# A change to a kernel

A Trainium2 kernel in raw Bass. Each change is traced through the code before it is run; then its result is given, and at the end why.

## The inputs

From the reference program:

~~~python
kernel_name = 'mk_macaron_d1_jaxref_r8_b32a26'
_drawn_inputs = setup_inputs
def setup_inputs(seed: int=0):
    np.random.seed(seed)
    _w = jnp.asarray
    def _L0_attn_setup():
        import jax, jax.numpy as jnp
        import numpy as np
        D_MODEL = 256
        N_HEADS = 16
        HEAD_DIM = D_MODEL // N_HEADS
        ROPE_THETA = 10000.0
        BATCH = 2
        SEQ_LEN = 256
        def _apply_rope(x):
            S = x.shape[2]
            inv_freq = 1.0 / ROPE_THETA ** (jnp.arange(0, HEAD_DIM, 2, dtype=jnp.float32) / HEAD_DIM)
            t = jnp.arange(S, dtype=jnp.float32)
            freqs = jnp.outer(t, inv_freq)
            cos = jnp.cos(freqs)
            sin = jnp.sin(freqs)
            x1 = x[..., 0::2]
            x2 = x[..., 1::2]
            rot = jnp.stack([x1 * cos - x2 * sin, x1 * sin + x2 * cos], axis=-1)
            return rot.reshape(x.shape)
        key = jax.random.key(seed)
        ks = jax.random.split(key, 5)
        scale = 1.0 / np.sqrt(D_MODEL)
        x = jax.random.normal(ks[0], (BATCH, SEQ_LEN, D_MODEL), dtype=jnp.float32)
        Wq = jax.random.normal(ks[1], (D_MODEL, D_MODEL), dtype=jnp.float32) * scale
        Wk = jax.random.normal(ks[2], (D_MODEL, D_MODEL), dtype=jnp.float32) * scale
        Wv = jax.random.normal(ks[3], (D_MODEL, D_MODEL), dtype=jnp.float32) * scale
        Wo = jax.random.normal(ks[4], (D_MODEL, D_MODEL), dtype=jnp.float32) * scale
        return {'x': x, 'Wq': Wq, 'Wk': Wk, 'Wv': Wv, 'Wo': Wo}
    _L0_attn_in = _L0_attn_setup()
    def _L0_ffn_setup():
        import jax, jax.numpy as jnp
        import numpy as np
        EPS = 1e-08
        def _bit_quant(w):
            scale = jnp.maximum(jnp.mean(jnp.abs(w)), EPS)
            w_ternary = jnp.clip(jnp.round(w / scale), -1.0, 1.0)
            return w + jax.lax.stop_gradient(w_ternary - w)
        key = jax.random.key(seed)
        k = jax.random.split(key, 5)
        emb, dff = (256, 1024)
        B, S = (4, 256)
        x = jax.random.normal(k[0], (B, S, emb), dtype=jnp.float32)
        w1 = jax.random.normal(k[1], (dff, emb), dtype=jnp.float32) * 0.02
        b1 = jax.random.normal(k[2], (dff,), dtype=jnp.float32) * 0.02
        w2 = jax.random.normal(k[3], (emb, dff), dtype=jnp.float32) * 0.02
        b2 = jax.random.normal(k[4], (emb,), dtype=jnp.float32) * 0.02
        return {'x': x, 'w1': w1, 'b1': b1, 'w2': w2, 'b2': b2}
    _L0_ffn_in = _L0_ffn_setup()
    _d = {'L0_attn_x': _L0_attn_in['x'], 'L0_attn_Wq': _L0_attn_in['Wq'], 'L0_attn_Wk': _L0_attn_in['Wk'], 'L0_attn_Wv': _L0_attn_in['Wv'], 'L0_attn_Wo': _L0_attn_in['Wo'], 'L0_ffn_w1': _L0_ffn_in['w1'], 'L0_ffn_b1': _L0_ffn_in['b1'], 'L0_ffn_w2': _L0_ffn_in['w2'], 'L0_ffn_b2': _L0_ffn_in['b2']}
    _x0 = _d['L0_attn_x']
    _d['L0_attn_x'] = jax.random.normal(jax.random.fold_in(jax.random.key(seed), 1), (16, 256, 256), dtype=_x0.dtype)
    del _x0
    return _d
def setup_inputs(seed=0):
    import zlib
    import numpy as np
    out = dict(_drawn_inputs(seed))
    spreads = {}
    factors = {'L0_attn_Wq': 8.0,
     'L0_attn_Wk': 8.0,
     'L0_attn_Wv': 8.0,
     'L0_attn_Wo': 8.0,
     'L0_ffn_b1': 8.0,
     'L0_ffn_b2': 200.0}
    for name, (base, spread) in spreads.items():
        noise = np.random.default_rng([zlib.crc32(name.encode()), seed]).standard_normal(out[name].shape)
        drawn = base * np.exp(spread * noise) if base else spread * noise
        out[name] = jnp.asarray(drawn.astype(out[name].dtype))
    for name, factor in factors.items():
        out[name] = (out[name] * factor).astype(out[name].dtype)
    return out
~~~

## The kernel

This version passes the check below. Parts that the changes do not touch are left out, as marked.

~~~python
import concourse.bass as bass
from concourse import mybir
from contextlib import ExitStack
import numpy as np
F32 = mybir.dt.float32
F32R = mybir.dt.float32r
BF16 = mybir.dt.bfloat16
ALU = mybir.AluOpType
ACT = mybir.ActivationFunctionType
AX = mybir.AxisListType
P = 128
BATCH, SEQ, D, F, HEADS = 16, 256, 256, 1024, 16
HD = D // HEADS
KC = D // P
FC = F // P
TILES = BATCH * SEQ // P
CT = 4
CHUNKS = TILES // CT
LAST = CHUNKS - 1
CN = CT * P
QT = SEQ // P
GROUPS = HEADS // 4
BY_ACT = (0, 2, 4)
BY_DVE = (1, 3, 5, 6, 7)
LN_EPS = 1e-5
QUANT_EPS = 1e-8
MASKED = -1e30
PARTS = 3
SPLIT = 6 * HD
ROWS = SPLIT + PARTS
def macaron_kernel(nc, x, w1t, b1, w2t, b2, wqk, wv, wo, rope_cos, rope_sin, out):
    ctx = ExitStack()
    with ctx:
        def sb(name, shape, dt=F32):
            return ctx.enter_context(nc.sbuf_tensor(name, shape, dt))
        def bank(name):
            return ctx.enter_context(nc.psum_tensor(name, [P, 512], F32))
        def sem(name):
            return ctx.enter_context(nc.semaphore(name))
        banks = [bank(f"bank{i}") for i in range(8)]
        scratch = nc.dram_tensor("qk_parts", (BATCH, PARTS, 4, HD, 8, SEQ), BF16, kind="Internal").ap()
        res = sb("res", [P, TILES, D])
        w1q = sb("w1q", [P, KC, F], F32R)
        w2q = sb("w2q", [P, FC, D], F32R)
        b1c = sb("b1c", [P, FC])
        b2h = sb("b2h", [P, D])
        wqk_hi, wqk_lo = sb("wqk_hi", [P, KC, 2 * D], F32R), sb("wqk_lo", [P, KC, 2 * D], F32R)
        wv_hi, wv_lo = sb("wv_hi", [P, KC, D], F32R), sb("wv_lo", [P, KC, D], F32R)
        wo_hi, wo_lo = sb("wo_hi", [P, KC, D], F32R), sb("wo_lo", [P, KC, D], F32R)
        cos_t = sb("cos_t", [P, QT, HD])
        sin_t = sb("sin_t", [P, QT, 2, HD // 2])
        ident = sb("ident", [P, P])
        ident_b = sb("ident_b", [P, P], BF16)
        mask_qk = sb("mask_qk", [P, 4, P], BF16)
# ... lines 55 to 72 left out
        bias_in, attw_in, x_in = sem("bias_in"), sem("attw_in"), sem("x_in")
# ... lines 74 to 83 left out
        def normaliser(pool, step, done, n, tiles):
            t = slice(0, tiles)
            mean_e, mean_o = stats[:, t, 1], stats[:, t, 4]
            pool.tensor_tensor(both[:, t, :], stats[:, t, 1:3], stats[:, t, 4:6], ALU.add).then_inc(step, 1)
            pool.tensor_tensor(apart[:, t], mean_e, mean_o, ALU.subtract).then_inc(step, 1)
            pool.wait_ge(step, 5 * n + 2)
            pool.tensor_tensor(apart[:, t], apart[:, t], apart[:, t], ALU.mult).then_inc(step, 1)
            pool.tensor_scalar(variance[:, t], both[:, t, 1], 4.0 / D, 4.0 * LN_EPS, ALU.mult, ALU.add).then_inc(step, 1)
            pool.tensor_scalar(mean[:, t], both[:, t, 0], 0.5, None, ALU.mult)
            pool.wait_ge(step, 5 * n + 4)
# ... lines 94 to 98 left out
        def moments(pool, n):
            pool.wait_ge(ln_stat, CT * n + CT)
            normaliser(pool, ln_mom, ln_rstd, n, CT)
        def ln_stats(c):
            for t in range(CT):
                nc.vector.bn_stats(stats[:, t, :], res[:, CT * c + t, :]).then_inc(ln_stat, 1)
        def ln_apply(dve, c, n):
            dve.wait_ge(ln_rstd, 2 * n + 2)
            for t in range(CT):
                nc.vector.tensor_scalar(xn[:, t, :], res[:, CT * c + t, :], mean[:, t:t + 1], rstd[:, t:t + 1],
                                        ALU.subtract, ALU.mult).then_inc(xn_ready, 1)
        def transpose_x(pe, n):
            pe.wait_ge(xn_ready, CT * n + CT)
            pe.wait_ge(xt_lo_s, KC * n)
            for k in range(KC):
                for t in range(CT):
                    last = nc.tensor.transpose(banks[k][:, t * P:(t + 1) * P], xn[:, t, k * P:(k + 1) * P], ident[:])
                last.then_inc(xt_ps, 1)
        def round_xt(act, n):
            for k in range(KC):
                act.wait_ge(xt_ps, KC * n + k + 1)
                nc.scalar.copy(xt_hi[:, k, :], banks[k][:]).then_inc(xt_hi_s, 1)
        def split_xt(dve, n):
            for k in range(KC):
# ... lines 123 to 139 left out
        def feed_forward(phase):
# ... lines 141 to 143 left out
            with nc.sbuf_tensor(f"g{phase}", [P, FC, CN], F32) as g, \
                    nc.sbuf_tensor(f"g_hi{phase}", [P, FC, CN], F32R) as g_hi, \
                    nc.sbuf_tensor(f"g_lo{phase}", [P, FC, CN], F32R) as g_lo, ExitStack() as staging:
                if phase == 0:
                    def st(name, shape):
                        return staging.enter_context(nc.sbuf_tensor(name, shape, F32))
# ... lines 150 to 155 left out
                def threshold(m):
                    nc.vector.wait_ge(s_mean, m + 1)
                    nc.vector.tensor_scalar(thr[:, m, 0:1], y_bank[m][:, 0:1], QUANT_EPS, 0.5, ALU.max, ALU.mult).then_inc(s_thr, 1)
                    nc.vector.wait_ge(s_thr, 2 * m + 1)
                    nc.vector.tensor_scalar(thr[:, m, 1:2], thr[:, m, 0:1], -1.0, None, ALU.mult).then_inc(s_thr, 1)
                @block.sync
                def _(sp):
                    if phase == 0:
                        def load_x(c):
                            sp.dma_start(res[:, bass.ts(c, CT), :], x[bass.ts(c, CN), :].rearrange("(t p) d -> p t d", p=P))\
                              .then_inc(x_in, 16)
                        load_x(0)
                        for k in range(2):
                            sp.dma_start(w1f[:, k, :], w1t[k * P:(k + 1) * P, :]).then_inc(w1_in[k], 16)
                        w2v = w2t.rearrange("(c p) f -> p c f", p=P)
                        for k in range(2):
                            sp.dma_start(w2f[:, 4 * k:4 * k + 4, :], w2v[:, 4 * k:4 * k + 4, :]).then_inc(w2_in, 16)
                        for _, _, full, src in att_weights:
                            sp.dma_start(full[:], src.rearrange("(c p) f -> p c f", p=P)).then_inc(attw_in, 16)
                        sp.dma_start(cos_t[:], rope_cos.rearrange("(c p) f -> p c f", p=P)).then_inc(attw_in, 16)
                        sp.dma_start(sin_t[:], rope_sin.rearrange("(c p) a f -> p c a f", p=P)).then_inc(attw_in, 16)
                        with sp.Fori(1, CHUNKS) as c:
                            sp.wait_ge(x_in, 16 * c)
                            load_x(c)
                        sp.wait_ge(attw_in, 80)
                    else:
                        with sp.Fori(0, CHUNKS) as c:
                            sp.wait_ge(y_done, CT * (base + c) + CT + 2)
                            sp.dma_start(out[bass.ts(c, CN), :].rearrange("(t p) d -> p t d", p=P), res[:, bass.ts(c, CT), :])\
                              .then_inc(out_s, 16)
                        sp.wait_ge(out_s, 16 * CHUNKS)
                @block.gpsimd
                def _(pool):
                    if phase == 0:
                        constants(pool)
                        moments(pool, 0)
                        pool.wait_ge(bias_in, 32)
                        pool.tensor_scalar(b2h[:], b2f[:], 0.5, None, ALU.mult).then_inc(b2_ready, 1)
                        pool.wait_ge(s_thr, 4)
                        for k in range(4):
                            pool.tensor_scalar(tern[1][:, k * 512:(k + 1) * 512], raw[1][:, k * 512:(k + 1) * 512],
                                               thr[:, 1, 1:2], None, ALU.is_lt).then_inc(s_low, 1)
                        pool.wait_ge(b2_ready, 1)
                    def residual(c):
                        pool.wait_ge(xn_ready, CT * (norm + c) + CT)
                        pool.tensor_tensor(res[:, bass.ts(c, CT), :], res[:, bass.ts(c, CT), :],
                                           b2h[:].unsqueeze(1).broadcast_to([P, CT, D]), ALU.add).then_inc(xb_ready, 1)
                    residual(0)
                    with pool.Fori(1, CHUNKS) as c:
                        moments(pool, c + norm)
                        residual(c)
                    if phase == 0:
                        moments(pool, CHUNKS)
                        for n, (hi, lo, full, _) in enumerate(att_weights):
                            pool.wait_ge(s_whi, n + 1)
                            pool.tensor_tensor(lo[:], full[:], hi[:].bitcast(F32), ALU.subtract).then_inc(s_wlo, 1)
                        pool.wait_ge(s_wlo, len(att_weights))
                @block.vector
                def _(dve):
                    if phase == 0:
# ... lines 216 to 222 left out
                        dve.wait_ge(s_fold, 2)
                        nc.vector.tensor_reduce(wtot[:, 0:1], wsum[:], AX.X, ALU.add).then_inc(s_tot, 1)
                        ln_apply(dve, 0, 0)
                        threshold(0)
                        for half in range(2):
                            f = slice(half * F // 2, (half + 1) * F // 2)
                            if half == 0:
                                dve.wait_ge(s_thr, 2)
                            nc.vector.tensor_scalar(w1q[:, :, f], w1f[:, :, f], thr[:, 0, 1:2], None, ALU.is_lt).then_inc(s_low1, 1)
                            dve.wait_ge(s_low1, half + 1)
                            nc.vector.scalar_tensor_tensor(w1q[:, :, f], w1f[:, :, f], thr[:, 0, 0:1], w1q[:, :, f].bitcast(F32),
                                                           ALU.is_gt, ALU.subtract).then_inc(s_quant, 1)
                            if half == 0:
                                split_xt(dve, 0)
                                dve.wait_ge(s_fold2, 4)
                                nc.vector.tensor_reduce(wtot[:, 1:2], wsum2[:], AX.X, ALU.add).then_inc(s_tot, 1)
                        threshold(1)
                    def low_part(gc, f):
                        if f in BY_ACT:
                            dve.wait_ge(ghi_act, len(BY_ACT) * gc + BY_ACT.index(f) + 1)
                        else:
                            dve.wait_ge(ghi_s, len(BY_DVE) * gc + BY_DVE.index(f) + 1)
                        nc.vector.tensor_tensor(g_lo[:, f, :], g[:, f, :], g_hi[:, f, :].bitcast(F32), ALU.subtract)\
                          .then_inc(glo_s, 1)
# ... lines 247 to 252 left out
                    def chunk(c, following):
# ... lines 254 to 259 left out
                        for f in range(FC):
                            if f in BY_DVE:
                                dve.wait_ge(g_ready, 4 + FC * gc + f + 1)
                                nc.vector.tensor_copy(g_hi[:, f, :], g[:, f, :]).then_inc(ghi_s, 1)
                            if f > 0:
                                if first and f % 2 == 1:
# ... lines 266 to 284 left out
                def _(act):
                    act.preload_act_table(ACT.Gelu)
                    if phase == 0:
                        act.sem_inc(g_ready, 4)
                        with nc.allow_non_contiguous_dma(reason="b1 is 4 KiB in all"):
                            act.dma_start(b1c[:], b1.rearrange("(c p) -> p c", p=P)).then_inc(bias_in, 16)
                        act.dma_start(b2f[:], b2.partition_broadcast(P)).then_inc(bias_in, 16)
                    def chunk(c, more):
                        gc = c + base
                        for f in range(FC):
                            act.wait_ge(h_ready, FC * gc + f + 1)
                            nc.scalar.activation(g[:, f, :], h_bank[f % 4][:], ACT.Gelu, bias=b1c[:, f:f + 1]).then_inc(g_ready, 1)
                            if f - 1 in BY_ACT:
                                act.wait_ge(g_ready, 4 + FC * gc + f)
                                nc.scalar.copy(g_hi[:, f - 1, :], g[:, f - 1, :]).then_inc(ghi_act, 1)
                        if more:
                            round_xt(act, c + norm + 1)
                    if phase == 0:
                        act.wait_ge(w2_in, 32)
                        for k in range(4):
                            nc.scalar.activation(g[:, k, :], raw[1][:, k * 512:(k + 1) * 512], ACT.Abs,
                                                 accum_out=wsum2[:, k:k + 1]).then_inc(s_fold2, 1)
                        round_xt(act, 0)
                        act.wait_ge(attw_in, 80)
                        for hi, _, full, _ in att_weights:
                            nc.scalar.copy(hi[:], full[:]).then_inc(s_whi, 1)
                        act.wait_ge(bias_in, 32)
                        act.wait_ge(s_fold2, 4)
                    with act.Fori(0, LAST) as c:
                        chunk(c, True)
                    chunk(LAST, phase == 0)
# ... lines 316 to 360 left out
        with nc.sbuf_tensor("v_all", [P, TILES, D], F32) as v_all, ExitStack() as heads:
            q6, k6 = ([heads.enter_context(nc.sbuf_tensor(f"{n}6_{p}", [ROWS, HEADS, SEQ], BF16)) for p in range(2)] for n in "qk")
            v_pad = [heads.enter_context(nc.sbuf_tensor(f"v_pad{p}", [P, QT, HEADS, 32], F32)) for p in range(2)]
# ... lines 364 to 369 left out
Q_RUNS = ((0, 0, 2), (2, 0, 3), (5, 0, 1))
K_RUNS = ((0, 0, 3), (3, 0, 1), (4, 0, 2))
LOADS = 16 * (len(Q_RUNS) + len(K_RUNS))
def load_heads(sp, scratch, q6, k6, loaded, at, par, half):
    heads = slice(8 * half, 8 * half + 8)
    for buf, qk, runs in ((q6, 0, Q_RUNS), (k6, 1, K_RUNS)):
        for slot, part, n in runs:
            sp.dma_start(buf[par][slot * HD:(slot + n) * HD, heads, :].rearrange("r h s -> r (h s)"),
                         scratch[at, part:part + n, 2 * qk + half].rearrange("a d h s -> (a d) (h s)")
                         if n == 1 else scratch[at, part:part + n, 2 * qk + half].rearrange("a d h s -> a d (h s)"))\
              .then_inc(loaded[par][half], 16)
def project(nc, sem, banks, scratch, res, v_all, wqk_hi, wqk_lo, wv_hi, wv_lo, cos_t, sin_t, ident, ident_b,
            stats, normaliser, mean, rstd, xn, xt_hi, xt_lo, q6, k6, v_pad, loaded, pad_cols, ones_rows):
    (stat_s, mom_s, rstd_s, xn_s, xt_ps, hi_s, lo_s, qk_ready, v_ready, rope_s, rot_s, top_s,
     rest_s, mid_s, low_s, parts_ps, parts_sb, stored, v_done, ones_in) = (sem("qkv_" + n) for n in (
        "stat", "mom", "rstd", "xn", "xt_ps", "hi", "lo", "qk_ready", "v_ready", "rope", "rot", "top",
        "rest", "mid", "low", "parts_ps", "parts_sb", "stored", "v_done", "ones_in"))
    xt_bank, qk_bank, v_bank, part_bank = banks[0], banks[1:3], banks[3:5], banks[5:8]
    PAIRS = BATCH // 2
    def steady(eng, body):
        for b in range(2):
            body(b, b, 0)
        with eng.Fori(1, PAIRS - 2) as i:
            for k in range(2):
                body(2 * i + k, k, i)
        for b in range(BATCH - 4, BATCH):
            body(b, b % 2, b // 2)
    def known(b, least, most):
        return not isinstance(b, int) or least <= b <= most
    with nc.sbuf_tensor("by_cos", [P, QT, 2 * D], F32) as by_cos, nc.sbuf_tensor("by_sin", [P, QT, 2 * D], F32) as by_sin, \
            nc.sbuf_tensor("rot", [P, QT, 2 * D], F32) as rot, nc.sbuf_tensor("rest", [P, QT, 2 * D], F32) as rest, \
            nc.sbuf_tensor("parts", [P, QT, PARTS, 2 * D], BF16) as parts, \
            nc.sbuf_tensor("parts_t", [P, PARTS, 4, SEQ], BF16) as parts_t, nc.Block() as block:
        xt = [(xt_hi[:, :, k * SEQ:(k + 1) * SEQ], xt_lo[:, :, k * SEQ:(k + 1) * SEQ]) for k in range(2)]
        xt_view = xt_bank[:].rearrange("p (k n) -> p k n", k=KC)
        @block.vector
        def _(dve):
            def statistics(pair):
                for t in range(CT):
                    nc.vector.bn_stats(stats[:, t, :], res[:, CT * pair + t, :]).then_inc(stat_s, 1)
            def normalise(pair):
                dve.wait_ge(rstd_s, 2 * pair)
                for t in range(CT):
                    nc.vector.tensor_scalar(xn[:, t, :], res[:, CT * pair + t, :], mean[:, t:t + 1], rstd[:, t:t + 1],
                                            ALU.subtract, ALU.mult).then_inc(xn_s, 1)
            def low_xt(b, par):
                dve.wait_ge(hi_s, b - 1)
                nc.vector.tensor_tensor(xt[par][1], xt_view, xt[par][0].bitcast(F32), ALU.subtract).then_inc(lo_s, 1)
            def take_rest(b):
                for t in range(QT):
                    dve.wait_ge(top_s, QT * b + t + 1)
                    nc.vector.tensor_tensor(rest[:, t, :], rot[:, t, :], parts[:, t, 0, :], ALU.subtract).then_inc(rest_s, 1)
            def rotate(b):
                for t in range(QT):
                    dve.wait_ge(qk_ready, QT * b + t + 1)
                    nc.vector.tensor_tensor(by_cos[:, t, :].rearrange("p (a d h) -> p a d h", a=4, h=8),
                                            qk_bank[t][:].rearrange("p (a d h) -> p a d h", a=4, h=8),
                                            cos_t[:, t, :].unsqueeze(1).unsqueeze(3).broadcast_to([P, 4, HD, 8]), ALU.mult)
                    q = qk_bank[t][:].rearrange("p (a d e h) -> p a d e h", a=4, e=2, h=8)
                    s = by_sin[:, t, :].rearrange("p (a d e h) -> p a d e h", a=4, e=2, h=8)
                    for e in range(2):
                        last = nc.vector.tensor_tensor(s[:, :, :, e, :], q[:, :, :, 1 - e, :],
                                                       sin_t[:, t, e, :].unsqueeze(1).unsqueeze(3).broadcast_to([P, 4, HD // 2, 8]),
                                                       ALU.mult)
                    last.then_inc(rope_s, 1)
            def body(b, par, pair):
                if known(b, 1, BATCH):
                    take_rest(b - 1)
                if known(b, 1, BATCH - 2):
                    low_xt(b + 1, 1 - par)
                rotate(b)
                if par == 0 and known(b, 0, BATCH - 4):
                    normalise(pair + 1)
                if par == 1 and known(b, 0, BATCH - 5):
                    statistics(pair + 2)
            statistics(1)
            steady(dve, body)
            take_rest(BATCH - 1)
        @block.gpsimd
        def _(pool):
            def moments(pair):
                pool.wait_ge(stat_s, CT * pair)
                normaliser(pool, mom_s, rstd_s, pair - 1, CT)
            def low(b):
                for t in range(QT):
                    pool.wait_ge(mid_s, QT * b + t + 1)
                    pool.tensor_tensor(parts[:, t, 2, :], rest[:, t, :], parts[:, t, 1, :], ALU.subtract).then_inc(low_s, 1)
            def body(b, par, pair):
                if known(b, 1, BATCH):
                    low(b - 1)
                for t in range(QT):
                    pool.wait_ge(rope_s, QT * b + t + 1)
                    pool.tensor_tensor(rot[:, t, :], by_cos[:, t, :], by_sin[:, t, :], ALU.add).then_inc(rot_s, 1)
                if par == 1 and known(b, 0, BATCH - 5):
                    moments(pair + 2)
            moments(1)
            steady(pool, body)
            low(BATCH - 1)
        @block.scalar
        def _(act):
            def round_xt(b, par):
                act.wait_ge(xt_ps, b - 1)
                nc.scalar.copy(xt[par][0], xt_view).then_inc(hi_s, 1)
            def middle(b):
                for t in range(QT):
                    act.wait_ge(rest_s, QT * b + t + 1)
                    nc.scalar.copy(parts[:, t, 1, :], rest[:, t, :]).then_inc(mid_s, 1)
            def evacuate(b):
                act.wait_ge(stored, 16 * b)
                for j in range(PARTS):
                    act.wait_ge(parts_ps, PARTS * b + j + 1)
                    nc.scalar.copy(parts_t[:, j, :, :].rearrange("p a s -> p (a s)"), part_bank[j][:].bitcast(BF16))\
                      .then_inc(parts_sb, 1)
            def body(b, par, pair):
                if known(b, 1, BATCH - 2):
                    round_xt(b + 1, 1 - par)
                if known(b, 1, BATCH):
                    middle(b - 1)
                for t in range(QT):
                    act.wait_ge(v_ready, QT * b + t + 1)
                    nc.scalar.copy(v_all[:, QT * b + t, :], v_bank[t][:, 0:D]).then_inc(v_done, 1)
                if known(b, 1, BATCH):
                    evacuate(b - 1)
                for t in range(QT):
                    act.wait_ge(rot_s, QT * b + t + 1)
                    nc.scalar.copy(parts[:, t, 0, :], rot[:, t, :]).then_inc(top_s, 1)
            for p in range(2):
                nc.scalar.copy(v_pad[p][:, :, :, HD:2 * HD],
                               pad_cols[:].unsqueeze(1).unsqueeze(1).broadcast_to([P, QT, HEADS, HD]))
            steady(act, body)
            middle(BATCH - 1)
            evacuate(BATCH - 1)
        @block.tensor
        def _(pe):
            def transpose_x(b, par):
                pe.wait_ge(xn_s, 2 * (b - par))
                if known(b, 3, BATCH):
                    pe.wait_ge(lo_s, b - 2)
                for k in range(KC):
                    for t in range(QT):
                        last = nc.tensor.transpose(xt_bank[:, k * SEQ + t * P:k * SEQ + (t + 1) * P],
                                                   xn[:, QT * par + t, k * P:(k + 1) * P], ident[:])
                last.then_inc(xt_ps, 1)
            def transpose_parts(b):
                for j in range(PARTS):
                    pe.wait_ge((top_s, mid_s, low_s)[j], QT * b + QT)
                    if known(b, 1, BATCH):
                        pe.wait_ge(parts_sb, PARTS * (b - 1) + j + 1)
                    view = part_bank[j][:].bitcast(BF16).rearrange("p (a s) -> p a s", a=4)
                    for t in range(QT):
                        for a in range(4):
                            last = nc.tensor.transpose(view[:, a, t * P:(t + 1) * P], parts[:, t, j, a * P:(a + 1) * P], ident_b[:])
                    last.then_inc(parts_ps, 1)
            passes = [(k, a, w) for a, w in ((0, 0), (0, 1), (1, 0)) for k in range(KC)]
            def body(b, par, pair):
                if known(b, 2, BATCH - 2):
                    transpose_x(b + 1, 1 - par)
                if known(b, 2, BATCH):
                    pe.wait_ge(hi_s, b - 1)
                    pe.wait_ge(lo_s, b - 1)
                for t in range(QT):
                    for o, w_hi, w_lo, ready, used in ((qk_bank[t][:], wqk_hi, wqk_lo, qk_ready, rope_s),
                                                       (v_bank[t][:, 0:D], wv_hi, wv_lo, v_ready, v_done)):
                        if known(b, 1, BATCH):
                            pe.wait_ge(used, QT * b - QT + t + 1)
                        for n, (k, a, w) in enumerate(passes):
                            last = nc.tensor.matmul(o, xt[par][a][:, k, t * P:(t + 1) * P], (w_hi, w_lo)[w][:, k, :],
                                                    start=n == 0, stop=n == len(passes) - 1)
                        last.then_inc(ready, 1)
                if isinstance(b, int) and b == 1:
                    transpose_x(2, 0)
                if known(b, 1, BATCH):
                    transpose_parts(b - 1)
            steady(pe, body)
            transpose_parts(BATCH - 1)
        @block.sync
        def _(sp):
            def store(b):
                sp.wait_ge(parts_sb, PARTS * b + PARTS)
                sp.dma_start(scratch[b].rearrange("j a d h s -> (d h) (j a) s"),
                             parts_t[:].rearrange("p j a s -> p (j a) s")).then_inc(stored, 16)
            for p in range(2):
                sp.dma_start(k6[p][SPLIT:ROWS, :, :], ones_rows[:].unsqueeze(1).broadcast_to([PARTS, HEADS, SEQ])).then_inc(ones_in, 16)
            sp.wait_ge(ones_in, 32)
            store(0)
            store(1)
            sp.wait_ge(stored, 32)
            for n in range(4):
                load_heads(sp, scratch, q6, k6, loaded, n // 2, n // 2, n % 2)
                store(2 + n)
            with sp.Fori(6, BATCH) as b:
                store(b)
            sp.wait_ge(stored, 16 * BATCH)
def attend(nc, sem, banks, scratch, res, v_all, wo_hi, wo_lo, ident, ident_b, mask_qk, mask_kq, q6, k6, v_pad, loaded,
           following, moments, ln_stats, ln_apply, transpose_x, round_xt, split_xt):
    U = 3 * GROUPS
    HALF = HEADS // 2
# ... lines 567 to 572 left out
    with ExitStack() as ctx:
        def sb(name, shape, dt=F32):
            return ctx.enter_context(nc.sbuf_tensor(name, shape, dt))
# ... lines 576 to 585 left out
        block = ctx.enter_context(nc.Block())
# ... lines 587 to 635 left out
        def nothing(*_):
            pass
        @block.sync
        def _(sp):
            def T(b, g, u):
                if u == 2 and g % 2 == 1 and b.refill:
                    sp.wait_ge(t_ready, U * b.at + 3 * g + 3)
                    load_heads(sp, scratch, q6, k6, loaded, b.at + 2, b.par, g // 2)
            def MT(b, half):
                sp.wait_ge(mt_sb, 2 * b.at + half + 1)
                for j in range(PARTS):
                    sp.dma_start(q6[b.par][SPLIT + j:SPLIT + j + 1, HALF * half:HALF * half + HALF, :],
                                 mt[half][j * HALF:(j + 1) * HALF, :]).then_inc(m_loaded[b.par][half], 16)
            schedule(nothing, T, nothing, MT, nothing, nothing, nothing, nothing, nothing, sp.Fori)
        @block.gpsimd
        def _(pool):
            def pad(b):
                pool.tensor_copy(v_pad[b.par][:, :, :, 0:HD],
                                 v_all[:, bass.ts(b.at, QT), :].rearrange("p t (h e) -> p t h e", e=HD)).then_inc(vp_ready, 1)
            def MAX(b, half):
                n = 5 * (2 * b.at + half)
                pool.wait_ge(s_done, U * b.at + 6 * half + 6)
                pool.tensor_tensor(neg[:], zero[:], mx[:, half, :, :], ALU.subtract).then_inc(max_s, 1)
                if b.second or half:
                    pool.wait_ge(mt_ps, 2 * b.at + half)
                pool.tensor_tensor(m_parts[:, :, 0, :], zero[:], mx[:, half, :, :], ALU.subtract).then_inc(max_s, 1)
                pool.wait_ge(max_s, n + 2)
                pool.tensor_tensor(neg_rest[:], neg[:], m_parts[:, :, 0, :], ALU.subtract).then_inc(max_s, 1)
                pool.wait_ge(max_s, n + 3)
                pool.tensor_tensor(m_parts[:, :, 1, :], neg_rest[:], zero[:], ALU.add).then_inc(max_s, 1)
                pool.wait_ge(max_s, n + 4)
                pool.tensor_tensor(m_parts[:, :, 2, :], neg_rest[:], m_parts[:, :, 1, :], ALU.subtract).then_inc(max_s, 1)
            def PV(b, g):
                if g == GROUPS - 1 and b.refill:
                    pool.wait_ge(pv_done, GROUPS * b.at + GROUPS)
                    pad(b + 2)
            def NEXT(g):
                if g == 0:
                    moments(pool, following)
            pool.memset(m_parts[:], 0.0).then_inc(zeroed, 1)
            pool.wait_ge(zeroed, 1)
            pool.memset(zero[:], 0.0).then_inc(zeroed, 1)
            pool.wait_ge(zeroed, 2)
            for p in range(2):
                pad(Batch(p, p))
            schedule(nothing, nothing, MAX, nothing, PV, nothing, nothing, nothing, NEXT, pool.Fori)
# ... lines 682 to 724 left out
        def _(act):
            def T(b, g, u):
                if u == 0 and (b.second or g >= 2):
                    act.wait_ge(pv_done, GROUPS * b.at + g - 1)
                act.wait_ge(t_ready, U * b.at + 3 * g + u + 1)
                nc.scalar.activation(probs[g % 2][:, 512 * u:512 * u + 512], t_ring[(3 * g + u) % 2][:], ACT.Exp, scale=0.25)\
                  .then_inc(t_done, 1)
            def PV(b, g):
                act.wait_ge(pv_done, GROUPS * b.at + g + 1)
                if b.second or g >= 2:
                    act.wait_ge(turned, GROUPS * b.at + g - 1)
                nc.scalar.copy(o_sb[g % 2][:], o_bank[g % 2][:, 0:SEQ]).then_inc(o_copied, 1)
            def MT(b, half):
                act.wait_ge(mt_ps, 2 * b.at + half + 1)
                if b.second:
                    act.wait_ge(m_loaded[1 - b.par][half], 48 * b.before)
                nc.scalar.copy(mt[half][:], turn_bank[0:PARTS * HALF, 0:SEQ // 2].bitcast(BF16)).then_inc(mt_sb, 1)
            def ANT(b):
                act.wait_ge(att_ps, b.at + 1)
                nc.scalar.copy(att_hi[:].rearrange("p k s -> p (k s)"), out_bank[:]).then_inc(att_hi_s, 1)
            def NEXT(g):
                if g == 3:
                    round_xt(act, following)
            act.preload_act_table(ACT.Exp)
            schedule(nothing, T, nothing, MT, PV, nothing, ANT, nothing, NEXT, act.Fori)
        @block.tensor
        def _(pe):
# ... lines 752 to 811 left out
            def OT(b, g):
# ... lines 813 to 821 left out
                last.then_inc(turned, 1)
            def MT(b, half):
                pe.wait_ge(max_s, 10 * b.at + 5 * half + 5)
                if b.second:
                    pe.wait_ge(normed, GROUPS * (b.at - 1) + 2 * half)
                elif half:
                    pe.wait_ge(mt_sb, 1)
# ... lines 829 to 854 left out
class Batch:
    def __init__(self, at, par):
        self.at, self.par = at, par
    def __add__(self, n):
        return Batch(self.at + n, (self.par + n) % 2)
    def __sub__(self, n):
        return Batch(self.at - n, (self.par - n) % 2)
    @property
    def known(self):
        return isinstance(self.at, int)
    @property
# ... lines 866 to 871 left out
    last = property(lambda self: self.known and self.at == BATCH - 1)
# ... lines 873 to 875 left out
def kernel(**inputs):
# ... lines 877 to 880 left out
    angle = np.outer(np.arange(SEQ, dtype=np.float32), freq).astype(np.float32)
    cos, sin = np.cos(angle), np.sin(angle)
    def by_row(w):
        return np.asarray(w).T.reshape(D, 2, 8, HD).transpose(0, 1, 3, 2).reshape(D, D)
    arrays = {
        "x": inputs["L0_attn_x"].reshape(BATCH * SEQ, D),
        "w1t": inputs["L0_ffn_w1"].T,
# ... lines 888 to 890 left out
        "wqk": np.concatenate([by_row(inputs["L0_attn_Wq"]), by_row(inputs["L0_attn_Wk"])], axis=1),
        "wv": inputs["L0_attn_Wv"].T,
        "wo": inputs["L0_attn_Wo"].T,
        "rope_cos": np.repeat(cos, 2, axis=1),
        "rope_sin": np.stack([-sin, sin], axis=1),
    }
    arrays = {n: np.ascontiguousarray(a) for n, a in arrays.items()}
    args = [nc.dram_tensor(n, a.shape, mybir.dt.from_np(a.dtype), kind="ExternalInput").ap() for n, a in arrays.items()]
    out = nc.dram_tensor("out", (BATCH * SEQ, D), F32, kind="ExternalOutput").ap()
# ... lines 900 to 903 left out
~~~

## The check

Each version is built for the chip and then run in the instruction-level simulator with its race detector on. The run must end, and the outputs must be finite and agree with the reference within bounds. A version can fail by a data race, a semaphore race, a deadlock, NaN or inf, wrong values, a read of memory that it has not written, or a refusal by the build. The simulator fills memory that was never written with NaN and refuses most reads of bytes that still belong to an earlier tile. The race detector takes semaphore waits and drains, with what follows from them, as order. Queue order serves between TensorE's matmuls and transposes, except in the row-tile case below; on another engine it does not order a compute instruction's write after an earlier compute instruction's read, whatever the distance. It also counts as data races, when nothing orders them, two engines on one PSUM bank and 32-partition quadrant, reads included; two matmuls from different row tiles of one tiling mode into one bank and quadrant; and two Pool instructions in which different Q7 cores both read or both write the same 16 partitions, the cores being counted from each operand's start partition. A wait on an engine's compute instruction covers its earlier compute instructions. Most reads of SBUF or PSUM bytes last written under another tensor's name are refused, padding included.

## Change 1, to the kernel above

~~~diff
--- before.py
+++ after.py
@@ -38,7 +38,7 @@
         def sem(name):
             return ctx.enter_context(nc.semaphore(name))
         banks = [bank(f"bank{i}") for i in range(8)]
-        scratch = nc.dram_tensor("qk_parts", (BATCH, PARTS, 4, HD, 8, SEQ), BF16, kind="Internal").ap()
+        scratch = nc.dram_tensor("qk_parts", (BATCH, PARTS, 2, 2, HD // 2, HEADS, SEQ), BF16, kind="Internal").ap()
         res = sb("res", [P, TILES, D])
         w1q = sb("w1q", [P, KC, F], F32R)
         w2q = sb("w2q", [P, FC, D], F32R)
@@ -47,8 +47,8 @@
         wqk_hi, wqk_lo = sb("wqk_hi", [P, KC, 2 * D], F32R), sb("wqk_lo", [P, KC, 2 * D], F32R)
         wv_hi, wv_lo = sb("wv_hi", [P, KC, D], F32R), sb("wv_lo", [P, KC, D], F32R)
         wo_hi, wo_lo = sb("wo_hi", [P, KC, D], F32R), sb("wo_lo", [P, KC, D], F32R)
-        cos_t = sb("cos_t", [P, QT, HD])
-        sin_t = sb("sin_t", [P, QT, 2, HD // 2])
+        cos_t = sb("cos_t", [P, SEQ])
+        sin_t = sb("sin_t", [P, 2, SEQ])
         ident = sb("ident", [P, P])
         ident_b = sb("ident_b", [P, P], BF16)
         mask_qk = sb("mask_qk", [P, 4, P], BF16)
@@ -172,8 +172,8 @@
                             sp.dma_start(w2f[:, 4 * k:4 * k + 4, :], w2v[:, 4 * k:4 * k + 4, :]).then_inc(w2_in, 16)
                         for _, _, full, src in att_weights:
                             sp.dma_start(full[:], src.rearrange("(c p) f -> p c f", p=P)).then_inc(attw_in, 16)
-                        sp.dma_start(cos_t[:], rope_cos.rearrange("(c p) f -> p c f", p=P)).then_inc(attw_in, 16)
-                        sp.dma_start(sin_t[:], rope_sin.rearrange("(c p) a f -> p c a f", p=P)).then_inc(attw_in, 16)
+                        sp.dma_start(cos_t[:], rope_cos).then_inc(attw_in, 16)
+                        sp.dma_start(sin_t[:], rope_sin).then_inc(attw_in, 16)
                         with sp.Fori(1, CHUNKS) as c:
                             sp.wait_ge(x_in, 16 * c)
                             load_x(c)
@@ -375,16 +375,17 @@
     for buf, qk, runs in ((q6, 0, Q_RUNS), (k6, 1, K_RUNS)):
         for slot, part, n in runs:
             sp.dma_start(buf[par][slot * HD:(slot + n) * HD, heads, :].rearrange("r h s -> r (h s)"),
-                         scratch[at, part:part + n, 2 * qk + half].rearrange("a d h s -> (a d) (h s)")
-                         if n == 1 else scratch[at, part:part + n, 2 * qk + half].rearrange("a d h s -> a d (h s)"))\
+                         scratch[at, part:part + n, qk, :, :, heads, :].rearrange("a e d h s -> (a e d) (h s)")
+                         if n == 1 else scratch[at, part:part + n, qk, :, :, heads, :].rearrange("a e d h s -> a (e d) (h s)"))\
               .then_inc(loaded[par][half], 16)
 def project(nc, sem, banks, scratch, res, v_all, wqk_hi, wqk_lo, wv_hi, wv_lo, cos_t, sin_t, ident, ident_b,
             stats, normaliser, mean, rstd, xn, xt_hi, xt_lo, q6, k6, v_pad, loaded, pad_cols, ones_rows):
     (stat_s, mom_s, rstd_s, xn_s, xt_ps, hi_s, lo_s, qk_ready, v_ready, rope_s, rot_s, top_s,
-     rest_s, mid_s, low_s, parts_ps, parts_sb, stored, v_done, ones_in) = (sem("qkv_" + n) for n in (
+     rest_s, mid_s, low_s, v_done, ones_in) = (sem("qkv_" + n) for n in (
         "stat", "mom", "rstd", "xn", "xt_ps", "hi", "lo", "qk_ready", "v_ready", "rope", "rot", "top",
-        "rest", "mid", "low", "parts_ps", "parts_sb", "stored", "v_done", "ones_in"))
-    xt_bank, qk_bank, v_bank, part_bank = banks[0], banks[1:3], banks[3:5], banks[5:8]
+        "rest", "mid", "low", "v_done", "ones_in"))
+    stored = [sem(f"qkv_stored{p}") for p in range(2)]
+    xt_bank, qk_bank, v_bank = banks[0], (banks[1:3], banks[3:5]), banks[5:7]
     PAIRS = BATCH // 2
     def steady(eng, body):
         for b in range(2):
@@ -396,10 +397,12 @@
             body(b, b % 2, b // 2)
     def known(b, least, most):
         return not isinstance(b, int) or least <= b <= most
-    with nc.sbuf_tensor("by_cos", [P, QT, 2 * D], F32) as by_cos, nc.sbuf_tensor("by_sin", [P, QT, 2 * D], F32) as by_sin, \
-            nc.sbuf_tensor("rot", [P, QT, 2 * D], F32) as rot, nc.sbuf_tensor("rest", [P, QT, 2 * D], F32) as rest, \
-            nc.sbuf_tensor("parts", [P, QT, PARTS, 2 * D], BF16) as parts, \
-            nc.sbuf_tensor("parts_t", [P, PARTS, 4, SEQ], BF16) as parts_t, nc.Block() as block:
+    def four(name, dt=F32):
+        return nc.sbuf_tensor(name, [P, 2, 2 * SEQ], dt)
+    with four("by_cos") as by_cos, four("by_sin") as by_sin, four("rot") as rot, four("rest") as rest, \
+            nc.sbuf_tensor("parts0", [P, PARTS, 2, 2 * SEQ], BF16) as parts0, \
+            nc.sbuf_tensor("parts1", [P, PARTS, 2, 2 * SEQ], BF16) as parts1, nc.Block() as block:
+        parts = parts0, parts1
         xt = [(xt_hi[:, :, k * SEQ:(k + 1) * SEQ], xt_lo[:, :, k * SEQ:(k + 1) * SEQ]) for k in range(2)]
         xt_view = xt_bank[:].rearrange("p (k n) -> p k n", k=KC)
         @block.vector
@@ -415,90 +418,78 @@
             def low_xt(b, par):
                 dve.wait_ge(hi_s, b - 1)
                 nc.vector.tensor_tensor(xt[par][1], xt_view, xt[par][0].bitcast(F32), ALU.subtract).then_inc(lo_s, 1)
-            def take_rest(b):
-                for t in range(QT):
-                    dve.wait_ge(top_s, QT * b + t + 1)
-                    nc.vector.tensor_tensor(rest[:, t, :], rot[:, t, :], parts[:, t, 0, :], ALU.subtract).then_inc(rest_s, 1)
-            def rotate(b):
-                for t in range(QT):
-                    dve.wait_ge(qk_ready, QT * b + t + 1)
-                    nc.vector.tensor_tensor(by_cos[:, t, :].rearrange("p (a d h) -> p a d h", a=4, h=8),
-                                            qk_bank[t][:].rearrange("p (a d h) -> p a d h", a=4, h=8),
-                                            cos_t[:, t, :].unsqueeze(1).unsqueeze(3).broadcast_to([P, 4, HD, 8]), ALU.mult)
-                    q = qk_bank[t][:].rearrange("p (a d e h) -> p a d e h", a=4, e=2, h=8)
-                    s = by_sin[:, t, :].rearrange("p (a d e h) -> p a d e h", a=4, e=2, h=8)
+            def take_rest(b, par):
+                for t in range(2):
+                    dve.wait_ge(top_s, 2 * b + t + 1)
+                    nc.vector.tensor_tensor(rest[:, t, :], rot[:, t, :], parts[par][:, 0, t, :], ALU.subtract).then_inc(rest_s, 1)
+            def rotate(b, par):
+                for t in range(2):
+                    dve.wait_ge(qk_ready, 2 * b + t + 1)
+                    q = qk_bank[par][t][:].rearrange("p (e s) -> p e s", e=2)
+                    nc.vector.tensor_tensor(by_cos[:, t, :].rearrange("p (e s) -> p e s", e=2), q,
+                                            cos_t[:].unsqueeze(1).broadcast_to([P, 2, SEQ]), ALU.mult)
                     for e in range(2):
-                        last = nc.vector.tensor_tensor(s[:, :, :, e, :], q[:, :, :, 1 - e, :],
-                                                       sin_t[:, t, e, :].unsqueeze(1).unsqueeze(3).broadcast_to([P, 4, HD // 2, 8]),
-                                                       ALU.mult)
+                        last = nc.vector.tensor_tensor(by_sin[:, t, e * SEQ:(e + 1) * SEQ], q[:, 1 - e, :], sin_t[:, e, :], ALU.mult)
                     last.then_inc(rope_s, 1)
             def body(b, par, pair):
                 if known(b, 1, BATCH):
-                    take_rest(b - 1)
+                    take_rest(b - 1, 1 - par)
                 if known(b, 1, BATCH - 2):
                     low_xt(b + 1, 1 - par)
-                rotate(b)
+                rotate(b, par)
                 if par == 0 and known(b, 0, BATCH - 4):
                     normalise(pair + 1)
                 if par == 1 and known(b, 0, BATCH - 5):
                     statistics(pair + 2)
             statistics(1)
             steady(dve, body)
-            take_rest(BATCH - 1)
+            take_rest(BATCH - 1, 1)
         @block.gpsimd
         def _(pool):
             def moments(pair):
                 pool.wait_ge(stat_s, CT * pair)
                 normaliser(pool, mom_s, rstd_s, pair - 1, CT)
-            def low(b):
-                for t in range(QT):
-                    pool.wait_ge(mid_s, QT * b + t + 1)
-                    pool.tensor_tensor(parts[:, t, 2, :], rest[:, t, :], parts[:, t, 1, :], ALU.subtract).then_inc(low_s, 1)
+            def low(b, par):
+                for t in range(2):
+                    pool.wait_ge(mid_s, 2 * b + t + 1)
+                    pool.tensor_tensor(parts[par][:, 2, t, :], rest[:, t, :], parts[par][:, 1, t, :], ALU.subtract).then_inc(low_s, 1)
             def body(b, par, pair):
                 if known(b, 1, BATCH):
-                    low(b - 1)
-                for t in range(QT):
-                    pool.wait_ge(rope_s, QT * b + t + 1)
+                    low(b - 1, 1 - par)
+                for t in range(2):
+                    pool.wait_ge(rope_s, 2 * b + t + 1)
                     pool.tensor_tensor(rot[:, t, :], by_cos[:, t, :], by_sin[:, t, :], ALU.add).then_inc(rot_s, 1)
                 if par == 1 and known(b, 0, BATCH - 5):
                     moments(pair + 2)
             moments(1)
             steady(pool, body)
-            low(BATCH - 1)
+            low(BATCH - 1, 1)
         @block.scalar
         def _(act):
             def round_xt(b, par):
                 act.wait_ge(xt_ps, b - 1)
                 nc.scalar.copy(xt[par][0], xt_view).then_inc(hi_s, 1)
-            def middle(b):
-                for t in range(QT):
-                    act.wait_ge(rest_s, QT * b + t + 1)
-                    nc.scalar.copy(parts[:, t, 1, :], rest[:, t, :]).then_inc(mid_s, 1)
-            def evacuate(b):
-                act.wait_ge(stored, 16 * b)
-                for j in range(PARTS):
-                    act.wait_ge(parts_ps, PARTS * b + j + 1)
-                    nc.scalar.copy(parts_t[:, j, :, :].rearrange("p a s -> p (a s)"), part_bank[j][:].bitcast(BF16))\
-                      .then_inc(parts_sb, 1)
+            def middle(b, par):
+                for t in range(2):
+                    act.wait_ge(rest_s, 2 * b + t + 1)
+                    nc.scalar.copy(parts[par][:, 1, t, :], rest[:, t, :]).then_inc(mid_s, 1)
             def body(b, par, pair):
                 if known(b, 1, BATCH - 2):
                     round_xt(b + 1, 1 - par)
                 if known(b, 1, BATCH):
-                    middle(b - 1)
-                for t in range(QT):
-                    act.wait_ge(v_ready, QT * b + t + 1)
-                    nc.scalar.copy(v_all[:, QT * b + t, :], v_bank[t][:, 0:D]).then_inc(v_done, 1)
-                if known(b, 1, BATCH):
-                    evacuate(b - 1)
-                for t in range(QT):
-                    act.wait_ge(rot_s, QT * b + t + 1)
-                    nc.scalar.copy(parts[:, t, 0, :], rot[:, t, :]).then_inc(top_s, 1)
+                    middle(b - 1, 1 - par)
+                act.wait_ge(v_ready, b + 1)
+                nc.scalar.copy(v_all[:, bass.ts(b, QT), :].rearrange("p t d -> p (t d)"), v_bank[par][:]).then_inc(v_done, 1)
+                if known(b, 2, BATCH):
+                    act.wait_ge(stored[par], 16 * pair)
+                for t in range(2):
+                    act.wait_ge(rot_s, 2 * b + t + 1)
+                    nc.scalar.copy(parts[par][:, 0, t, :], rot[:, t, :]).then_inc(top_s, 1)
             for p in range(2):
                 nc.scalar.copy(v_pad[p][:, :, :, HD:2 * HD],
                                pad_cols[:].unsqueeze(1).unsqueeze(1).broadcast_to([P, QT, HEADS, HD]))
             steady(act, body)
-            middle(BATCH - 1)
-            evacuate(BATCH - 1)
+            middle(BATCH - 1, 1)
         @block.tensor
         def _(pe):
             def transpose_x(b, par):
@@ -510,16 +501,6 @@
                         last = nc.tensor.transpose(xt_bank[:, k * SEQ + t * P:k * SEQ + (t + 1) * P],
                                                    xn[:, QT * par + t, k * P:(k + 1) * P], ident[:])
                 last.then_inc(xt_ps, 1)
-            def transpose_parts(b):
-                for j in range(PARTS):
-                    pe.wait_ge((top_s, mid_s, low_s)[j], QT * b + QT)
-                    if known(b, 1, BATCH):
-                        pe.wait_ge(parts_sb, PARTS * (b - 1) + j + 1)
-                    view = part_bank[j][:].bitcast(BF16).rearrange("p (a s) -> p a s", a=4)
-                    for t in range(QT):
-                        for a in range(4):
-                            last = nc.tensor.transpose(view[:, a, t * P:(t + 1) * P], parts[:, t, j, a * P:(a + 1) * P], ident_b[:])
-                    last.then_inc(parts_ps, 1)
             passes = [(k, a, w) for a, w in ((0, 0), (0, 1), (1, 0)) for k in range(KC)]
             def body(b, par, pair):
                 if known(b, 2, BATCH - 2):
@@ -527,39 +508,46 @@
                 if known(b, 2, BATCH):
                     pe.wait_ge(hi_s, b - 1)
                     pe.wait_ge(lo_s, b - 1)
+                for t in range(2):
+                    if known(b, 2, BATCH):
+                        pe.wait_ge(rope_s, 2 * (b - 2) + t + 1)
+                    for e in range(2):
+                        for n, (k, a, w) in enumerate(passes):
+                            last = nc.tensor.matmul(qk_bank[par][t][:, e * SEQ:(e + 1) * SEQ],
+                                                    (wqk_hi, wqk_lo)[w][:, k, (2 * t + e) * P:(2 * t + e + 1) * P],
+                                                    xt[par][a][:, k, :], start=n == 0, stop=n == len(passes) - 1)
+                    last.then_inc(qk_ready, 1)
+                if known(b, 2, BATCH):
+                    pe.wait_ge(v_done, b - 1)
                 for t in range(QT):
-                    for o, w_hi, w_lo, ready, used in ((qk_bank[t][:], wqk_hi, wqk_lo, qk_ready, rope_s),
-                                                       (v_bank[t][:, 0:D], wv_hi, wv_lo, v_ready, v_done)):
-                        if known(b, 1, BATCH):
-                            pe.wait_ge(used, QT * b - QT + t + 1)
-                        for n, (k, a, w) in enumerate(passes):
-                            last = nc.tensor.matmul(o, xt[par][a][:, k, t * P:(t + 1) * P], (w_hi, w_lo)[w][:, k, :],
-                                                    start=n == 0, stop=n == len(passes) - 1)
-                        last.then_inc(ready, 1)
+                    for n, (k, a, w) in enumerate(passes):
+                        last = nc.tensor.matmul(v_bank[par][:, t * D:(t + 1) * D], xt[par][a][:, k, t * P:(t + 1) * P],
+                                                (wv_hi, wv_lo)[w][:, k, :], start=n == 0, stop=n == len(passes) - 1)
+                last.then_inc(v_ready, 1)
                 if isinstance(b, int) and b == 1:
                     transpose_x(2, 0)
-                if known(b, 1, BATCH):
-                    transpose_parts(b - 1)
             steady(pe, body)
-            transpose_parts(BATCH - 1)
         @block.sync
         def _(sp):
-            def store(b):
-                sp.wait_ge(parts_sb, PARTS * b + PARTS)
-                sp.dma_start(scratch[b].rearrange("j a d h s -> (d h) (j a) s"),
-                             parts_t[:].rearrange("p j a s -> p (j a) s")).then_inc(stored, 16)
+            def store(b, par):
+                sp.wait_ge(low_s, 2 * b + 2)
+                sp.dma_start(scratch[b].rearrange("j q e d h s -> (d h) (j q e) s"),
+                             parts[par][:].rearrange("p j q (e s) -> p (j q e) s", e=2)).then_inc(stored[par], 16)
             for p in range(2):
                 sp.dma_start(k6[p][SPLIT:ROWS, :, :], ones_rows[:].unsqueeze(1).broadcast_to([PARTS, HEADS, SEQ])).then_inc(ones_in, 16)
             sp.wait_ge(ones_in, 32)
-            store(0)
-            store(1)
-            sp.wait_ge(stored, 32)
+            store(0, 0)
+            store(1, 1)
+            for par in range(2):
+                sp.wait_ge(stored[par], 16)
             for n in range(4):
                 load_heads(sp, scratch, q6, k6, loaded, n // 2, n // 2, n % 2)
-                store(2 + n)
-            with sp.Fori(6, BATCH) as b:
-                store(b)
-            sp.wait_ge(stored, 16 * BATCH)
+                store(2 + n, n % 2)
+            with sp.Fori(3, PAIRS) as i:
+                for k in range(2):
+                    store(2 * i + k, k)
+            for par in range(2):
+                sp.wait_ge(stored[par], 16 * PAIRS)
 def attend(nc, sem, banks, scratch, res, v_all, wo_hi, wo_lo, ident, ident_b, mask_qk, mask_kq, q6, k6, v_pad, loaded,
            following, moments, ln_stats, ln_apply, transpose_x, round_xt, split_xt):
     U = 3 * GROUPS
@@ -881,7 +869,7 @@
     angle = np.outer(np.arange(SEQ, dtype=np.float32), freq).astype(np.float32)
     cos, sin = np.cos(angle), np.sin(angle)
     def by_row(w):
-        return np.asarray(w).T.reshape(D, 2, 8, HD).transpose(0, 1, 3, 2).reshape(D, D)
+        return np.asarray(w).T.reshape(D, HEADS, HD // 2, 2).transpose(0, 3, 2, 1).reshape(D, D)
     arrays = {
         "x": inputs["L0_attn_x"].reshape(BATCH * SEQ, D),
         "w1t": inputs["L0_ffn_w1"].T,
@@ -891,8 +879,8 @@
         "wqk": np.concatenate([by_row(inputs["L0_attn_Wq"]), by_row(inputs["L0_attn_Wk"])], axis=1),
         "wv": inputs["L0_attn_Wv"].T,
         "wo": inputs["L0_attn_Wo"].T,
-        "rope_cos": np.repeat(cos, 2, axis=1),
-        "rope_sin": np.stack([-sin, sin], axis=1),
+        "rope_cos": np.repeat(cos.T, HEADS, axis=0),
+        "rope_sin": np.repeat(np.stack([-sin.T, sin.T], axis=1), HEADS, axis=0),
     }
     arrays = {n: np.ascontiguousarray(a) for n, a in arrays.items()}
     args = [nc.dram_tensor(n, a.shape, mybir.dt.from_np(a.dtype), kind="ExternalInput").ap() for n, a in arrays.items()]
~~~

### Trace

1. Hunks in order.
   - `scratch` is reshaped to (16, 3, 2, 2, 8, 16, 256), the same element count.
   - `cos_t` becomes [P, 256] and `sin_t` [P, 2, 256]. Their two loads lose the rearrange.
   - `load_heads` reads the new layout.
   - `project` drops `parts_ps`, `parts_sb` and the single `stored`, and gains `stored[0..1]`. Banks become xt 0, qk (1,2)/(3,4), v 5/6.
   - `parts_t` goes and `parts` is doubled.
   - DVE, Pool and ACT bodies take a parity. `evacuate` and `transpose_parts` go. PE produces q and k already transposed, and SP stores `parts[par]`.
   - The host's `by_row`, `rope_cos` and `rope_sin` are reordered.

2. Is the column order consistent? `reshape(D, HEADS, HD // 2, 2).transpose(0, 3, 2, 1)` takes column h·16+d·2+e to e·128+d·16+h. PE uses columns `(2 * t + e) * P` as stationary, so t=0 is q, t=1 is k, and the output partition is d·16+h. `np.repeat(cos.T, HEADS, axis=0)` puts cos of d at row d·16+h, and `rope_sin` has −sin at e=0. For e=0 the sum is x1·cos − x2·sin; for e=1 it is x2·cos + x1·sin. Both match the reference.

3. Matmul shapes. The stationary is [128, 128] and the moving operand `xt[par][a][:, k, :]` is [128, 256], both F32R; the output is 256 fp32, half a bank. The product is Wᵀx, i.e. q transposed. The three passes remain hi·hi, hi·lo and lo·hi.

4. Does the `start` of e=1 damage e=0 in the same bank? As the Trainium skill's PSUM page states, `first_mm` clears has_written bits over the bank, not data. The six matmuls of e=0 have all been issued by then and nothing accumulates there again. The two halves of `v_bank[par]` behave alike.

5. DRAM layout. The store merges (d h), strides 4096 and 256, into 128 rows of stride 256. It merges (j q e), strides 131072, 65536 and 32768, into 12. The SBUF side `p (j q e) s` is likewise dense, with partitions in dim 0. Both sides are [128, 12, 256]. The load with `heads` = 8·half..+8 merges (h s) to 2048 contiguous elements and (e d), 2 and 8, to 16 rows of stride 4096. With n=1, `a` has size 1. Row order e·8+d is the same for q6 and k6, so their contraction is unchanged, and heads stay in natural order for `v_pad` and the max rows.

6. qk banks. Bodies 0 and 1 use banks 1,2 and 3,4 without a wait. Body 2 waits `rope_s` ≥ 1, then ≥ 2, before reusing 1 and 2. That increment is on the last sine product, after the cosine read on DVE, and a wait covers earlier ones. Body 15 waits 27 and 28, batch 13. DVE reads a bank only after `qk_ready` on its last matmul, and t=1 lies in another bank. No two engines share one.

7. v banks. Body 2 waits `v_done` ≥ 1, and ACT gives one per batch, so batch 0 is out. Body 15 waits 14, batch 13. ACT waits `v_ready` ≥ b+1, raised after both halves. The copied shapes are [P, 512] on both sides.

8. `parts[par]` is reused after two batches. ACT waits `stored[par]` ≥ `16 * pair`: b=2 gives 16, b=11 (pair 5) gives 80, b=15 gives 112. Stores of that parity done by b−2 number exactly pair. Store(b) waits `low_s` ≥ 2b+2, which follows `mid_s`, `rest_s` and `top_s` of b, so the DVE, ACT and Pool accesses to the old contents are ordered too. The middle and low writes of b follow `top_s` of b, hence the same wait.

9. Can two stores on one semaphore overlap? Store(b+2) needs `low_s` of b+2, which descends from ACT's wait for store(b). One is in flight per parity, so every full multiple of 16 has one meaning. The final totals are 8 stores each, 128 = `16 * PAIRS`: b=0..5 by hand, 6..15 from `Fori(3, PAIRS)`. The four early loads come after both `stored` reach 16, hence read finished rows.

10. Removed waits: `transpose_parts` held PE on top, mid, low and `parts_sb`. Does anything else lean on them?
    - `rest`: `take_rest(b)` waits `top_s` of b, which follows `rot_s` of b, after Pool's `low(b-1)`, and ACT's `middle(b-1)` precedes that top copy.
    - `rot`: Pool waits `rope_s` of b, after `take_rest(b-1)`, which itself waited for the ACT read.
    - `by_cos`/`by_sin`: DVE's `take_rest(b-1)` saw `top_s`, so Pool's add of b−1 is done.
    - `xt[1-par]`: ACT waits `xt_ps` ≥ b, raised by PE after the matmuls of b−1; at b=1 it comes after body 1's matmuls. DVE's low part follows `hi_s`.
    - Bank 0: `transpose_x` of batch 3 waits `lo_s` ≥ 1, later ones likewise.
    - `xn`: `normalise` at even b follows `qk_ready` of b, which PE raises after `transpose_x(b+1)`.
    - `stats` and `mean`: statistics at b=1 follow `top_s` of 0, after Pool's `moments(1)`. Moments at odd b follow `rope_s` of b, after the preceding normalise.

11. Can it lock? Body 0 on PE needs nothing. DVE rotates 0 and normalises pair 1 to `xn_s` 4; PE transposes batch 2 at the end of body 1. ACT body 1 takes `xt_ps` 1, then `middle(0)` on `rest_s`, which DVE gives before waiting for `hi_s` 1. In a middle trip ACT rounds b+1 first, DVE does `take_rest(b-1)` from the previous trip's tops, Pool finishes `low(b-1)`, and SP stores it. The ACT wait on `stored` is for b−2, whose low part Pool finished in body b−1. At b=14 PE transposes 15 with `xn_s` 28, reached at b=12. The closing `take_rest`, `middle` and `low` of 15 chain to the last store.

12. Operands. Each DVE product has one PSUM input; the Pool touches SBUF only, all from partition 0. ACT writes bf16 to SBUF. The name tuple and its strings both count 17. `attw_in` still reaches 80 with five loads.

13. Space. The tables grow from 256 to 3072 bytes per partition. Project's own buffers stay at 16384+12288 = 28672. Growth is 2816 bytes; attend's list is left out, so its total cannot be formed.

14. Uninitialised data: both halves of every `parts` slice are written before store(b), `by_sin` is written for e=0 and 1, and the tables are loaded before the first block ends by `attw_in` 80.

15. No fault was found. The riskiest new access is the top copy into `parts[par]` while its store two batches back may be reading. It is closed by `act.wait_ge(stored[par], 16 * pair)`. The remaining doubt is the 2816 bytes against the unseen attend total. The forecast is a pass.

Verdict before the run: it passes the check (chance of passing: 88 in 100).

### Result

The version passed the check.

## Why change 1 passed

A near version failed with a semaphore race:

~~~text
SemaphoreRace: SP (I-2032) increments semaphore 153:qkv_stored from 16 to 32 and is not ordered after Activation (I-1546)'s wait for it >= 16, which can be met by SP (I-2030) (incremented it to 16) and also by this update: on hardware the wait may pass after either.
~~~

From that version to this one:

~~~diff
--- before.py
+++ after.py
@@ -382,7 +382,8 @@
             stats, normaliser, mean, rstd, xn, xt_hi, xt_lo, q6, k6, v_pad, loaded, pad_cols, ones_rows):
     (stat_s, mom_s, rstd_s, xn_s, xt_ps, hi_s, lo_s, qk_ready, v_ready, rope_s, rot_s, top_s,
-     rest_s, mid_s, low_s, stored, v_done, ones_in) = (sem("qkv_" + n) for n in (
+     rest_s, mid_s, low_s, v_done, ones_in) = (sem("qkv_" + n) for n in (
         "stat", "mom", "rstd", "xn", "xt_ps", "hi", "lo", "qk_ready", "v_ready", "rope", "rot", "top",
-        "rest", "mid", "low", "stored", "v_done", "ones_in"))
+        "rest", "mid", "low", "v_done", "ones_in"))
+    stored = [sem(f"qkv_stored{p}") for p in range(2)]
     xt_bank, qk_bank, v_bank = banks[0], (banks[1:3], banks[3:5]), banks[5:7]
     PAIRS = BATCH // 2
@@ -481,5 +482,5 @@
                 nc.scalar.copy(v_all[:, bass.ts(b, QT), :].rearrange("p t d -> p (t d)"), v_bank[par][:]).then_inc(v_done, 1)
                 if known(b, 2, BATCH):
-                    act.wait_ge(stored, 16 * (b - 1))
+                    act.wait_ge(stored[par], 16 * pair)
                 for t in range(2):
                     act.wait_ge(rot_s, 2 * b + t + 1)
@@ -532,5 +533,5 @@
                 sp.wait_ge(low_s, 2 * b + 2)
                 sp.dma_start(scratch[b].rearrange("j q e d h s -> (d h) (j q e) s"),
-                             parts[par][:].rearrange("p j q (e s) -> p (j q e) s", e=2)).then_inc(stored, 16)
+                             parts[par][:].rearrange("p j q (e s) -> p (j q e) s", e=2)).then_inc(stored[par], 16)
             for p in range(2):
                 sp.dma_start(k6[p][SPLIT:ROWS, :, :], ones_rows[:].unsqueeze(1).broadcast_to([PARTS, HEADS, SEQ])).then_inc(ones_in, 16)
@@ -538,5 +539,6 @@
             store(0, 0)
             store(1, 1)
-            sp.wait_ge(stored, 32)
+            for par in range(2):
+                sp.wait_ge(stored[par], 16)
             for n in range(4):
                 load_heads(sp, scratch, q6, k6, loaded, n // 2, n // 2, n % 2)
@@ -545,5 +547,6 @@
                 for k in range(2):
                     store(2 * i + k, k)
-            sp.wait_ge(stored, 16 * BATCH)
+            for par in range(2):
+                sp.wait_ge(stored[par], 16 * PAIRS)
 def attend(nc, sem, banks, scratch, res, v_all, wo_hi, wo_lo, ident, ident_b, mask_qk, mask_kq, q6, k6, v_pad, loaded,
            following, moments, ln_stats, ln_apply, transpose_x, round_xt, split_xt):
~~~

The riskiest place is the reuse of `parts[par]`: ACT's top copy of batch b overwrites a buffer that the DMA of `store(b - 2, par)` may still be reading. It is kept right by `act.wait_ge(stored[par], 16 * pair)`, with one semaphore per parity. On one semaphore at most one store is in flight: `store(b, par)` waits `low_s` ≥ 2b+2, which descends through mid, rest and top from that ACT wait for the previous store of the parity. So the value 16·pair can only mean that this parity's stores up to b−2 have finished.

The near version had one `stored` and `act.wait_ge(stored, 16 * (b - 1))`. At b=2 that is ≥ 16, while `store(0, 0)` and `store(1, 1)` can both be in flight, since `parts1` does not depend on ACT's wait. The message names this: SP's increment from 16 to 32 is not ordered after ACT's wait for ≥ 16, which either update may meet. The Trainium skill's DMA page gives the chip's side: two DMAs in flight on one semaphore can fill the count together from early engine completions, so the wait could pass before store 0 has finished. The page says one semaphore per in-flight slot, which the split supplies.

The trace in hindsight. The forecast was right. Step 9 decided it: one store in flight per parity, with step 8's `16 * pair` giving 16, 80 and 112 at b=2, 11 and 15; these recount correctly, as do the totals of 128. The open doubt, 2816 bytes of growth against an unseen attend total, is settled by the pass: the build accepted it. Step 13 rested on left-out lines and said so.

To carry over. When a staging buffer that a DMA reads becomes doubled, check that each buffer's stores count on their own semaphore, or that each store that a wait does not count is ordered after that wait or after the increments that it counts, so that every value waited for can be met only by the completions that it counts.
